# A change to a kernel

A Trainium2 kernel in raw Bass. Each change is traced through the code before it is run; then its result is given, and at the end why.

## The inputs

From the reference program:

~~~python
kernel_name = 'mk_metaformer_d1_conv_nchw512_r4_dc0041'
~~~

The reference program's inputs, by name, type and shape:

~~~text
x: float32 [16, 128, 28, 28]
L0_conv_dw_w: float32 [128, 1, 3, 3]
L0_conv_dw_b: float32 [128]
L0_conv_bn1_g: float32 [128]
L0_conv_bn1_b: float32 [128]
L0_conv_bn1_m: float32 [128]
L0_conv_bn1_v: float32 [128]
L0_conv_pw_w: float32 [128, 128, 1, 1]
L0_conv_pw_b: float32 [128]
L0_conv_bn2_g: float32 [128]
L0_conv_bn2_b: float32 [128]
L0_conv_bn2_m: float32 [128]
L0_conv_bn2_v: float32 [128]
L0_ffn_Wr: float32 [128, 8]
L0_ffn_W1: float32 [8, 128, 512]
L0_ffn_b1: float32 [8, 512]
L0_ffn_W2: float32 [8, 512, 128]
L0_ffn_b2: float32 [8, 128]
~~~

## The kernel

This version passes the check below. Parts that the changes do not touch are left out, as marked.

~~~python
from contextlib import ExitStack
import concourse.bass as bass
from concourse import mybir
ALU = mybir.AluOpType
ACT = mybir.ActivationFunctionType
AX_X = mybir.AxisListType.X
F32 = mybir.dt.float32
F16 = mybir.dt.float16
I32 = mybir.dt.int32
U32 = mybir.dt.uint32
ds = bass.ds
B, C, H, W = 16, 128, 28, 28
HW = H * W
P = 112
TPI = HW // P
TILES = B * TPI
N = B * HW
E, F, CAP = 8, 512, 1024
SB = CAP // 128
# ... lines 20 to 22 left out
HALF = HW // 2
LINES = H // 2
PW = W + 2
HS = CAP // 2
HC = C // 2
# ... lines 28 to 38 left out
LIMIT = float(CAP - B * OFFSET)
UNROLL = 5
BUFS = 4
ENDS = 4
SECOND = E // 2
# ... lines 44 to 49 stand in the diff
            step(pair, u)
    with eng.Fori(LOOP_FIRST, LOOP_END) as pair:
        for u in range(2):
            step(pair, u)
# ... lines 54 to 59 left out
    img, use = pair * 2 + o, pair + o // 2
    active = not isinstance(pair, int) or 0 <= img < B
    return active, img, o % 2, use
def since(number, first):
    return not isinstance(number, int) or number >= first
def build(nc, x, dw_w, dw_b, bn1_g, bn1_b, bn1_m, bn1_v, pw_w, pw_b, bn2_g, bn2_b, bn2_m, bn2_v,
# ... lines 66 to 70 left out
    with ExitStack() as ctx:
        def sb(name, shape, dt=F32):
            return ctx.enter_context(nc.sbuf_tensor(name, shape, dt))
        def sem(name):
            return ctx.enter_context(nc.semaphore(name))
        def pair_of(name):
            return [sem(f"{name}{q}") for q in range(2)]
# ... lines 78 to 81 left out
        rows_t = rows_dram.rearrange("(p i t) c -> p i t c", p=P, t=TPI)
        y_t = y_dram.rearrange("(p i t) c -> p i t c", p=P, t=TPI)
        psA, psB, psC, psD = (ctx.enter_context(nc.psum_tensor(f"ps{n}", [128, 2, 512], F32)) for n in "ABCD")
# ... lines 85 to 91 stand in the diff
        part_i = sb("part_i", [P, 3], I32)
        tile_col = sb("tile_col", [P, 1])
        slot_row = sb("slot_row", [P, CAP], F16)
        slot_col = sb("slot_col", [128, SB])
# ... lines 96 to 128 left out
        logits = sb("logits", [P, TILES * E])
# ... lines 130 to 135 left out
        mcol = sb("mcol", [128, 1])
# ... lines 137 to 139 left out
        sign_sum = sb("sign_sum", [128, 4], F16)
        same16 = sb("same16", [128, 128], F16)
        half_same = sb("half_same", [128, 128], F16)
# ... lines 143 to 145 left out
        lacking = sb("lacking", [128, 4])
        cnt = sb("cnt", [128, 4], F16)
        tcol = sb("tcol", [128, 4])
# ... lines 149 to 160 stand in the diff
        s_from = sb("s_from", [P, CAP], F16)
        s_to = sb("s_to", [P, CAP], F16)
        s_in = sb("s_in", [P, CAP], F16)
        s_cmp = sb("s_cmp", [128, SB, P])
        s_p = sb("s_p", [128, SB])
        slot_idx = sb("slot_idx", [128, E, SB], U32)
        w1 = sb("w1", [128, 2, F])
        w2 = sb("w2", [128, 2, FT * C])
        picked = sb("picked", [128, 2, SB, ROW])
        picked_in = [picked[:, 0, :, :], picked[:, 1, :, :]] + [
            spare[:, :, :].rearrange("s q n -> s (q n)")[:, 0:SB * ROW].rearrange("s (b r) -> s b r", r=ROW)
# ... lines 172 to 177 left out
        y_sum = sb("y_sum", [128, SB, C])
        gate_e = sb("gate_e", [128, SB])
        gate = sb("gate", [128, SB])
        y_rows = sb("y_rows", [128, 2, SB, C])
# ... lines 182 to 193 left out
        hidden_bank = [psB[:, 0, :], psB[:, 1, :], psC[:, 0, :], psC[:, 1, :]]
        last_logits = psC[0:P, 0, 0:TPI * E].rearrange("p (t e) -> p t e", e=E)
        row_logits = row_tiles[:, TPI, 0:TPI * E].rearrange("p (t e) -> p t e", e=E)
        s_ident, s_avg = sem("ident_ready"), sem("avg_ready")
        s_prm, s_w = sem("params_loaded"), sem("weights_loaded")
        s_cz, s_const = sem("eps_ready"), sem("consts_ready")
        s_setup, s_tiny, s_bnv, s_bns, s_wps, s_wsb = (sem(n) for n in (
            "setup_ready", "setup_math", "bn_var", "bn_std", "weights_turned", "weights_ready"))
        s_xin, s_xres = pair_of("x_in_loaded"), pair_of("x_res_loaded")
        s_t1, s_m1, s_std1, s_n1 = (sem(n) for n in ("ln_tokens", "ln_stats", "ln_std", "ln_normed"))
        s_ma, s_mb, s_mom, s_inv, s_sc = (sem(n) for n in ("sums_ready", "squares_ready", "moments", "inverses", "scales"))
        s_t2, s_pad, s_conv, s_taken, s_tap, s_h1, s_sg1, s_kp1, s_wm = (sem(n) for n in (
            "ln_channels", "padded", "conv_sums", "conv_taken", "taps_added", "act1_ready", "act1_signs", "keep1_ready", "pw_masked_ready"))
        s_pw, s_h2, s_sg2, s_kp2, s_x1 = (sem(n) for n in (
# ... lines 208 to 210 left out
        s_t3, s_m3, s_std3, s_n3, s_rl = (sem(n) for n in (
            "row_tokens", "row_stats", "row_std", "rows_taken", "row_logits"))
        s_rows = pair_of("rows_stored")
        s_yz, s_lz = sem("y_zeroed"), sem("late_y_zeroed")
        s_yf = [sem(f"first_y_loaded{k}") for k in range(B)]
        s_fd, s_fk = sem("first_y_turned"), sem("first_y_added")
# ... lines 217 to 224 stand in the diff
        s_pt, s_ptc, s_l1, s_gelu, s_l2, s_yb, s_yr = (sem(n) for n in (
            "picked_turned", "picked_T_ready", "hidden_sums", "hidden_ready", "out_sums", "out_biased", "out_rows"))
        s_b2 = sem("b2_loaded")
        s_ge, s_gt = sem("gate_exp"), sem("gate_ready")
        s_yl = [sem(f"late_y_loaded{k}") for k in range(B)]
        s_fo = [sem(f"out_stored{k}") for k in range(ENDS)]
        s_ft, s_fa = sem("final_turned"), sem("final_added")
        s_tapn, s_sdi, s_pd, s_odd, s_sgn = (sem(n) for n in (
            "inner_taps", "search_inner", "slot_count", "odd_dist_ready", "signs_summed"))
        s_bits, s_nest, s_fit, s_end = (sem(n) for n in ("next_bits", "nested_ready", "fitting_ready", "search_end"))
        s_pool, s_act, s_pe = sem("pool_past_waits"), sem("act_past_waits"), sem("pe_past_waits")
        s_pn = sem("picked_normed")
        s_need, s_landed = sem("blocks_needed"), sem("last_blocks_landed")
        s_blk = [sem(f"last_block_scattered{b}") for b in range(SB)]
# ... lines 239 to 245 stand in the diff
                sp.dma_start(x_in[:, q:q + 1, :], x_d[:, ds(img, 1), :]).then_inc(s_xin[q], 16)
            load_x(0, 0)
            for n, src in enumerate((bn1_g, bn1_b, bn1_m, bn1_v, bn2_g, bn2_b, bn2_m, bn2_v, dw_b, pw_b)):
                sp.dma_start(prm[:, n:n + 1], src.rearrange("(c a) -> c a", a=1)).then_inc(s_prm, 16)
            taps_d = dw_w.rearrange("c a h w -> c (a h w)")
            sp.dma_start(taps_w[:, :], taps_d).then_inc(s_prm, 16)
            sp.dma_start(taps_turned[0:HC, :], taps_d[HC:C, :]).then_inc(s_prm, 16)
            sp.dma_start(taps_turned[HC:C, :], taps_d[0:HC, :]).then_inc(s_prm, 16)
            load_x(1, 1)
            def store_rows(img, q):
                sp.wait_ge(s_rl, img + 1)
                sp.dma_start(rows_t[:, ds(img, 1), :, :].rearrange("p i t c -> p (i t) c"),
                             rows[:, q, :].rearrange("p (t c) -> p t c", c=ROW)).then_inc(s_rows[q], 16)
            def step(pair, u):
# ... lines 260 to 263 left out
                if on:
                    sp.wait_ge(s_pad, img * 2 + 2)
                    for to, of in ((0, HC), (HC, 0)):
                        sp.dma_start(x_turned[to:to + HC, q, :], x_pad[of:of + HC, q, LINES * PW:LINES * PW + LOWER])\
# ... lines 268 to 277 left out
                if on:
                    if since(img, 2):
                        sp.wait_ge(s_x1, img - 1)
                    sp.dma_start(x_res[:, q:q + 1, :], x_d[:, ds(img, 1), :]).then_inc(s_xres[q], 16)
                    if isinstance(img, int) and img == 0:
                        sp.wait_ge(s_const, 1)
                    sp.dma_start(y_t[:, ds(img, 1), :, :].rearrange("p i t c -> p (i t) c"),
                                 zero_rows.rearrange("p (t c) -> p t c", c=C)).then_inc(s_yz, 16)
            steps(sp, step)
            for img in range(B - 3, B):
                store_rows(img, img % 2)
            def load_w(e, q):
                sp.dma_start(w1[:, q:q + 1, :], w1_d[:, ds(e, 1), :]).then_inc(s_w1[q], 16)
                sp.dma_start(w2[:, q, :].rearrange("p (t d) -> p t d", d=C),
                             w2_d[:, ds(e, 1), :, :].rearrange("p e t d -> p (e t) d")).then_inc(s_w2[q], 16)
            load_w(0, 0)
            sp.dma_start(b2_rows[:, :, :], b2.rearrange("(a e) d -> a e d", a=1).to_broadcast([128, E, C])).then_inc(s_b2, 16)
            load_w(1, 1)
            for img in range(B):
                sp.dma_start(late_t[:, ds(img, 1), :, :].rearrange("p i t c -> p (i t) c"),
                             zero_rows.rearrange("p (t c) -> p t c", c=C)).then_inc(s_lz, 16)
            def load_first(img):
                sp.dma_start(sums_in[img].rearrange("p (t c) -> p t c", c=C),
                             y_t[:, ds(img, 1), :, :].rearrange("p i t c -> p (i t) c")).then_inc(s_yf[img], 16)
            for e in range(2, E - 1):
                sp.wait_ge(s_l2, (e - 1) * 2)
# ... lines 304 to 310 stand in the diff
            for img in range(B):
                load_first(img)
            sp.wait_ge(s_l2, (E - 2) * 2)
            load_w(E - 1, (E - 1) % 2)
            sp.wait_ge(s_sca[0], 16 * SB * E // 2)
            sp.wait_ge(s_sca[1], 16 * SB * (E // 2 - 1))
            sp.wait_ge(s_need, 2)
            def load_late(img):
                sp.wait_ge(s_fd, 2 * img + 2)
                at = LAST_TILES + img
                sp.wait_ge(s_landed, sp.value_load(need[at:at + 1, 0:1], min_val=1, max_val=SB))
                sp.dma_start(sums_in[img].rearrange("p (t c) -> p t c", c=C),
                             late_t[:, ds(img, 1), :, :].rearrange("p i t c -> p (i t) c")).then_inc(s_yl[img], 16)
            for img in range(B):
                load_late(img)
                if img >= B - STORED_BY_SP:
                    stored = img - (B - STORED_BY_SP)
                    sp.wait_ge(s_fa, stored + 1)
                    sp.dma_start(out_d[:, ds(stored, 1), :], o_img[stored % ENDS]).then_inc(s_fo[stored % ENDS], 16)
            sp.wait_ge(s_landed, SB)
            for k in range(ENDS):
                sp.wait_ge(s_fo[k], 16 * B // ENDS)
# ... lines 333 to 335 left out
        def _(pool):
# ... lines 337 to 340 left out
            nc.gpsimd.affine_select(out=ident[:, :], in_=ident[:, :], compare_op=ALU.not_equal, fill=1.0,
# ... lines 342 to 356 left out
            nc.gpsimd.iota(slot_row[:, :], pattern=[[1, CAP]], base=0, channel_multiplier=0,
                           allow_small_or_imprecise_dtypes=True)
            nc.gpsimd.iota(slot_col[:, :], pattern=[[128, SB]], base=0, channel_multiplier=1,
                           allow_small_or_imprecise_dtypes=True).then_inc(s_const, 1)
            def gather(e, half):
                k = e % BUFS
# ... lines 363 to 371 stand in the diff
                    ).then_inc(s_gat[half][k], 16)
            def scatter(e):
                q = e % 2
                if e == SECOND:
                    pool.wait_ge(s_lz, 16 * B)
                elif e >= 1:
                    pool.wait_ge(s_sca[1 - q], (e + 1) // 2 * (16 * SB))
                if e == SECOND + 1:
                    pool.wait_ge(s_sca[q], SECOND // 2 * (16 * SB))
                sums = y_dram if e < SECOND else late_dram
                for b in range(SB):
# ... lines 383 to 385 left out
                    at = bass.IndirectOffsetOnAxis(ap=slot_idx[:, e, b:b + 1], axis=0)
                    if e == E - 1:
                        nc.gpsimd.indirect_dma_start(out=sums, out_offset=at, in_=y_rows[:, q, b, :],
                                                     in_offset=None, compute_op=ALU.add).then_inc(s_blk[b], 16)
                    elif e in (0, SECOND):
                        nc.gpsimd.indirect_dma_start(out=sums, out_offset=at, in_=y_rows[:, q, b, :],
                                                     in_offset=None).then_inc(s_sca[q], 16)
# ... lines 393 to 398 stand in the diff
            for e in range(3):
                gather(e, 0)
                gather(e, 1)
# ... lines 402 to 419 left out
        def _(act):
# ... lines 421 to 432 left out
            def step(pair, u):
# ... lines 434 to 441 left out
                if on1:
                    nc.scalar.activation(ln_sm[:, 4, :], ln_sm[:, 3, :], ACT.Sqrt, bias=eps_c[0:P, :],
                                         scale=1.0 / C).then_inc(s_std1, 1)
                if on6:
                    nc.scalar.activation(row_sm[:, 4, :], row_sm[:, 3, :], ACT.Sqrt, bias=eps_t[0:P, :],
                                         scale=1.0 / C).then_inc(s_std3, 1)
# ... lines 448 to 459 left out
                if on1:
# ... lines 461 to 463 left out
                    for tiles in BANK_TILES:
                        for t in tiles:
                            ins = nc.scalar.activation(ln_tok[:, q1, t * C:(t + 1) * C], ln_tiles[:, t, :], ACT.Identity,
# ... lines 467 to 505 left out
            nc.scalar.activation(row_sm[:, 4, :], row_sm[:, 3, :], ACT.Sqrt, bias=eps_t[0:P, :],
                                 scale=1.0 / C).then_inc(s_std3, 1)
            copy_rows(LAST_BUT_ONE, LAST_BUT_ONE % 2, LAST_BUT_ONE // 2)
            act.wait_ge(s_mom, B + 4)
            nc.scalar.activation(sm[:, 4, :], sm[:, 3, :], ACT.Sqrt, bias=eps_t[0:P, :],
                                 scale=1.0 / C).then_inc(s_std3, 1)
            act.wait_ge(s_lg, 1)
            copy_rows(LAST, LAST % 2, LAST // 2, last_logits)
            def count_signs(r, last=False):
                act.wait_ge(s_cand, r + 1)
                for column, lo in ((3, 0),) if last else ((3, 0), (2, HALF)):
                    value = 0 if last else column
                    ins = nc.scalar.activation(signs[:, lo:HW] if column == 3 else signs2[:, :], odd_dist[:, lo:HW].bitcast(F32),
                                               ACT.Sign, bias=cand[:, value:value + 1].bitcast(F32), scale=-1.0,
                                               accum_out=sign_sum[:, column:column + 1])
                ins.then_inc(s_sgn, 1)
            def take_logits(a):
                act.wait_ge(s_ltt, a + 1)
                nc.scalar.activation(logits_T[:, a * 4 * P:(a + 1) * 4 * P], psD[0:P, a, 0:4 * P],
                                     ACT.Copy).then_inc(s_ltc, 1)
            nc.scalar.activation(warm[:, 0:1], eps_c[:, :], ACT.Exp)
            act.wait_ge(s_odd, 1)
            for k in range(UNROLL):
# ... lines 529 to 534 stand in the diff
            with act.Fori(1, (ROUNDS - 1) // UNROLL) as turn:
                for k in range(UNROLL):
                    count_signs(turn * UNROLL + k)
            count_signs(ROUNDS - 1, True)
            def take_turned(e, h):
                act.wait_ge(s_pt, e * 2 + h + 1)
                nc.scalar.activation(picked_T[:, h * HS:(h + 1) * HS], psA[:, h, :], ACT.Copy).then_inc(s_ptc, 1)
            def gate_exps(e):
                for h in range(2):
                    act.wait_ge(s_gat[h][e % BUFS], e // BUFS * (8 * SB) + 8 * SB)
# ... lines 545 to 547 left out
                nc.scalar.activation(gate_e[:, :], picked_in[e % BUFS][:, :, C + e:C + e + 1].rearrange("s b a -> s (b a)"),
                                     ACT.Exp, bias=neg_max[:, ds(e, 1)]).then_inc(s_ge, 1)
            def last_gate_exps(h):
                e = E - 1
                act.wait_ge(s_gat[h][e % BUFS], e // BUFS * (8 * SB) + 8 * SB)
# ... lines 553 to 566 left out
            def expert(e):
# ... lines 568 to 588 left out
                elif e < E - 2:
                    for h in range(2):
                        take_turned(e + 1, h)
# ... lines 592 to 598 stand in the diff
            for b in range(SB):
                act.wait_ge(s_blk[b], 16)
                act.sem_inc(s_landed, 1)
            for img in range(STORED_BY_SP, B):
                act.wait_ge(s_fa, img + 1)
                act.dma_start(out_d[:, ds(img, 1), :], o_img[img % ENDS]).then_inc(s_fo[img % ENDS], 16)
        @block.tensor
        def _(pe):
            pe.wait_ge(s_ident, 1)
            def turn_weights():
                pe.wait_ge(s_avg, 1)
                pe.wait_ge(s_w, 48)
                nc.tensor.transpose(psD[:, 0, 0:128], pw_raw[:, :], ident[:, :])
                nc.tensor.transpose(psD[:, 0, 128:128 + E * FT], b1_raw[:, :], ident[0:E * FT, 0:E * FT])
                nc.tensor.matmul(psD[:, 0, 384:384 + E], avg[:, :], wr_raw[:, :], start=True, stop=True).then_inc(s_wps, 1)
            def conv_taps(img, q, use):
# ... lines 615 to 621 left out
                for n in range(PE_TAPS):
                    dy, dx = TAPS[n]
                    for half, weights, lines in ((0, tap_diag, x_pad_v), (1, tap_turned, x_turned_v)):
                        for row in range(2):
                            of = slice(row * HC, row * HC + HC)
                            col = row if half == 0 else 1 - row
                            ins = nc.tensor.matmul(psC[col * HC:col * HC + HC, half, 0:HALF].rearrange("c (h w) -> c h w", w=W),
# ... lines 629 to 631 left out
            def step(pair, u):
# ... lines 633 to 636 left out
                if on:
# ... lines 638 to 641 left out
                    for a, tiles in enumerate(BANK_TILES):
                        pe.wait_ge(s_n1, img * 2 + a + 1)
                        for t in tiles:
                            ins = nc.tensor.transpose(psB[:, a, (t % 4) * P:(t % 4 + 1) * P],
# ... lines 646 to 659 left out
                if on:
                    pe.wait_ge(s_xin[q], use * 16 + 16)
                    for a, tiles in enumerate(BANK_TILES):
                        if since(img, 1):
                            pe.wait_ge(s_n1, img * 2 + a - 1)
                        for t in tiles:
                            ins = nc.tensor.transpose(ln_tiles[:, t, :], x_in[:, q, t * P:(t + 1) * P], ident[:, :])
# ... lines 667 to 676 left out
            def turn_rows(img, q, logits_to=row_logits):
                pe.wait_ge(s_x1, img + 1)
                for t in range(TPI):
                    ins = nc.tensor.transpose(row_tiles[:, t, :], x1[:, q, t * P:(t + 1) * P], ident[:, :])
                    if t == BANK_TILES[0][-1]:
                        ins.then_inc(s_t3, 1)
                if isinstance(img, int) and img == LAST:
                    ins.then_inc(s_lx, 1)
                for t in range(TPI):
                    ins = nc.tensor.matmul(logits_to[:, t, :], x1[:, q, t * P:(t + 1) * P], wr_c[:, :],
                                           start=True, stop=True)
                ins.then_inc(s_t3, 1)
            steps(pe, step)
# ... lines 690 to 696 left out
            for t in range(TPI):
                ins = nc.tensor.transpose(psA[:, t // 4, (t % 4) * P:(t % 4 + 1) * P], by_tile[:, t, :], ident[0:P, 0:P])
            ins.then_inc(s_sp, 1)
            pe.wait_ge(s_sd, 1)
            nc.tensor.transpose(psB[0:1, 0, 0:128], bmax[:, 0:1], ident[:, :]).then_inc(s_sp, 1)
            pe.wait_ge(s_sd, 2)
            nc.tensor.transpose(psB[:, 0, 128:129], mrow[:, 2, :], ident[0:1, 0:1]).then_inc(s_sp, 1)
            pe.wait_ge(s_n3, B)
            by_expert = logits[:, :].rearrange("p (k e) -> p e k", e=E)
            for a in range(2):
# ... lines 707 to 712 stand in the diff
                pe.wait_ge(s_cnt, r + 1)
                nc.tensor.matmul(psA[:, 0, 0:4], same16[:, :], cnt[:, :], start=False, stop=True).then_inc(s_tot, 1)
            with pe.Fori(0, (ROUNDS - 1) // UNROLL) as turn:
                for k in range(UNROLL):
                    totals(turn * UNROLL + k)
# ... lines 718 to 742 stand in the diff
                pe.wait_ge(s_pn, e * 2 + h + 1)
                for b in range(4):
                    ins = nc.tensor.transpose(psA[:, h, b * 128:(b + 1) * 128], picked_in[e % BUFS][:, h * 4 + b, 0:C], ident[:, :])
                ins.then_inc(s_pt, 1)
# ... lines 747 to 753 stand in the diff
                pe.wait_ge(s_ptc, e * 2 + h + 1)
                for f in some:
                    if h == 1:
# ... lines 757 to 762 left out
                    nc.tensor.matmul(hidden_bank[f], w1[:, q, f * 128:(f + 1) * 128], picked_T[:, h * HS:(h + 1) * HS],
# ... lines 764 to 766 left out
            def down(e, q, h):
                first = isinstance(e, int) and e in (0, E - 1) and h == 0
                pe.wait_ge(s_gelu, e * (2 * FT) + FT if first else e * (2 * FT) + (FT + 3 + h))
                for b in range(4):
                    lo = h * HS + b * 128
                    for f in range(FT):
                        ins = nc.tensor.matmul((psA if first else psC)[:, h, b * C:(b + 1) * C], hid[:, f, lo:lo + 128],
# ... lines 774 to 783 stand in the diff
                hidden(0, 0, 0, {2: slot_ranks})
                turn_picked(0, 1)
                hidden(0, 0, 1, {}, range(2))
# ... lines 787 to 791 left out
                slot_ranks(3)
                for h in range(2):
                    turn_picked(1, h)
            def expert(e, q, use, ahead, another):
                pe.wait_ge(s_w1[q], use * 16 + 16)
                for h in range(2):
                    slot_work = ({2: first_ties}, {1: slot_ranks})[h] if ahead else {}
# ... lines 799 to 805 left out
            def turn_first(img):
                region = fold_regions[img % 2]
                pe.wait_ge(s_yf[img], 16)
                for a, tiles in enumerate(BANK_TILES):
                    if img >= 2:
                        pe.wait_ge(s_fk, img * 2 + a - 3)
                    for t in tiles:
                        ins = nc.tensor.transpose(region[:, a, (t % 4) * P:(t % 4 + 1) * P],
                                                  sums_in[img][:, t * C:(t + 1) * C], ident[0:P, 0:P])
# ... lines 815 to 821 stand in the diff
                pe.wait_ge(s_fk, 2 * FOLD_SPOTS[0].stop)
                hidden(e, q, 0, {})
                pe.wait_ge(s_w2[q], use * 16 + 16)
# ... lines 825 to 841 left out
            for img in range(B):
# ... lines 843 to 845 left out
                for t in range(TPI):
                    ins = nc.tensor.transpose(end_regions[img % ENDS][:, t // 4, (t % 4) * P:(t % 4 + 1) * P],
# ... lines 848 to 850 left out
        def _(dve):
            def stats(img):
                for a, tiles in enumerate(BANK_TILES):
                    dve.wait_ge(s_t1, img * 2 + a + 1)
                    for t in tiles:
                        ins = nc.vector.bn_stats(st[:, t, :], ln_tiles[:, t, :])
                ins.then_inc(s_m1, 1)
            def row_stats(img, q):
                dve.wait_ge(s_n3, img + 1)
                for t in range(TPI):
                    ins = nc.vector.bn_stats(st[:, TPI + t, :], rows_v[:, q, t, 0:C])
# ... lines 862 to 896 left out
            def first_tap(img, q, h):
# ... lines 898 to 900 left out
                ins = tap(q, 0, h, True).then_inc(s_taken, 1)
# ... lines 902 to 1010 left out
            def last_rows():
                third, second, last = LAST - 2, LAST_BUT_ONE, LAST
                number = B + 2
# ... lines 1014 to 1025 left out
                for t in BANK_TILES[1]:
                    ins = nc.vector.bn_stats(st[:, TPI + t, :], row_tiles[:, t, :])
# ... lines 1028 to 1060 left out
            nc.vector.tensor_scalar(dist[:, 4 * P:HW], lb, mcol[:, :], -1.0, ALU.subtract, ALU.mult).then_inc(s_sd, 1)
            dve.wait_ge(s_sd, 3)
            nc.vector.tensor_scalar(odd_dist[:, :], dist[:, :].bitcast(I32), 1, None, ALU.bitwise_or).then_inc(s_odd, 1)
            def count(column, value, n, offset):
                return nc.vector.tensor_scalar(junk[:, column, 0:n], dist[:, 0:n], value.bitcast(F32), -offset, ALU.is_lt, ALU.add,
                                               accum_out=cnt[:, column:column + 1])
            sums = psA[:, 0, 0:4]
            def search_round(r):
# ... lines 1069 to 1072 left out
                nc.vector.tensor_tensor(nested[:, :, :], cand[:, :].unsqueeze(1).to_broadcast([128, 4, 4]),
                                        round_bits[:, :].unsqueeze(2).to_broadcast([128, 4, 4]), ALU.bitwise_or).then_inc(s_nest, 1)
                dve.wait_ge(s_nest, r + 1)
                dve.wait_ge(s_tot, r + 1)
                nc.vector.scalar_tensor_tensor(fitting[:, :, :], sums.unsqueeze(1).to_broadcast([128, 4, 4]), LIMIT,
                                               nested[:, :, :].bitcast(F32), ALU.is_lt, ALU.mult).then_inc(s_fit, 1)
                nc.vector.tensor_scalar(round_bits[:, :], round_bits[:, :], 2, None, ALU.logical_shift_right).then_inc(s_bits, 1)
                dve.wait_ge(s_fit, r + 1)
                nc.vector.reduce_max(cand[:, :].bitcast(F32), fitting[:, :, :], AX_X).then_inc(s_cand, 1)
            with dve.Fori(0, (ROUNDS - 1) // UNROLL) as turn:
                for k in range(UNROLL):
# ... lines 1084 to 1090 stand in the diff
            nc.vector.scalar_tensor_tensor(fitting[:, 0, 0:1], psA[:, 0, 1:2], LIMIT, cand[:, 2:3].bitcast(F32),
                                           ALU.is_lt, ALU.mult).then_inc(s_end, 1)
            dve.wait_ge(s_end, 1)
            nc.vector.scalar_tensor_tensor(lacking[:, 0:1], lacking[:, 1:2], 0.0, lacking[:, 3:4], ALU.is_le, ALU.mult)\
                .then_inc(s_end, 1)
            dve.wait_ge(s_end, 2)
# ... lines 1097 to 1156 stand in the diff
                for b in range(4 * h, 4 * h + 4):
                    row = picked_in[k][:, b, :]
# ... lines 1159 to 1169 stand in the diff
            norm_picked(0, 1)
            slots_c(2)
            slots_d(2)
            def bias_out(e, h):
                dve.wait_ge(s_l2, e * 2 + h + 1)
                sums = psA if isinstance(e, int) and e in (0, E - 1) and h == 0 else psC
                nc.vector.tensor_tensor(y_sum[:, 4 * h:4 * h + 4, :], sums[:, h, :].rearrange("s (b d) -> s b d", d=C),
                                        b2_rows[:, ds(e, 1), :].to_broadcast([128, 4, C]), ALU.add).then_inc(s_yb, 1)
            def weigh(e, q, use, h):
                dve.wait_ge(s_gt, e + 1 + (h if e == E - 1 else 0))
                dve.wait_ge(s_yb, e * 2 + h + 1)
                if since(e, 2):
                    dve.wait_ge(s_sca[q], use * (16 * SB))
                nc.vector.tensor_tensor(y_rows[:, q, 4 * h:4 * h + 4, :], y_sum[:, 4 * h:4 * h + 4, :],
                                        gate[:, 4 * h:4 * h + 4].unsqueeze(2).to_broadcast([128, 4, C]), ALU.mult).then_inc(s_yr, 1)
            def expert(e, q, use, ahead):
# ... lines 1186 to 1188 left out
                if ahead:
                    slots_a(e + 3)
                    slots_b(e + 3)
# ... lines 1192 to 1245 left out
            for img in range(B):
# ... lines 1247 to 1250 left out
                for a, (lo, n) in enumerate(((0, 4 * P), (4 * P, 3 * P))):
                    ins = nc.vector.tensor_tensor(o_img[k][:, 0, lo:lo + n], end_regions[k][:, a, 0:n],
# ... lines 1253 to 1276 left out
~~~

## The check

Each version is built for the chip and then run in the instruction-level simulator with its race detector on. The run must end, and the outputs must be finite and agree with the reference within bounds. A version can fail by a data race, a semaphore race, a deadlock, NaN or inf, wrong values, a read of memory that it has not written, or a refusal by the build. The simulator fills memory that was never written with NaN and refuses most reads of bytes that still belong to an earlier tile.

## Change 1, to the kernel above

~~~diff
--- before.py
+++ after.py
@@ -44,6 +44,16 @@
 FOLD_SPOTS = (range(0, 4), range(4, 10), range(10, B))
 STORED_BY_SP = 8
 LAST_TILES = (TPI - 1) * B
+HALVES = ((0, 4), (4, 8))
+FIRST_PIECES = ((0, 1), (1, 4), (4, 8))
+def pieces(e):
+    return FIRST_PIECES if e == 0 else HALVES
+def pieces_before(e):
+    return sum(len(pieces(k)) for k in range(e))
+def found(e, half):
+    return pieces_before(e) + len(pieces(e)) - 1 + half
+def slot_steps(e):
+    return e * 6 + pieces_before(e)
 def steps(eng, step):
     for pair in range(LOOP_FIRST):
         for u in range(2):
@@ -85,7 +95,7 @@
         ident = sb("ident", [128, 128])
         ones = sb("ones", [128, 128])
         avg = sb("avg", [128, 128])
-        before = sb("before", [P, P])
+        before = sb("before", [P, P], F16)
         same_expert = sb("same_expert", [128, 128])
         mod_i = sb("mod_i", [128, 128], I32)
         tile_row = sb("tile_row", [P, P])
@@ -149,12 +159,11 @@
         bc = sb("bc", [128, 4, E])
         neg_max = sb("neg_max", [128, E])
         logits_T = sb("logits_T", [P, E * P])
-        s_d = sb("s_d", [P, P])
         s_lt = sb("s_lt", [P, P])
         s_eq = sb("s_eq", [P, P])
-        s_run = sb("s_run", [P, 2, P])
+        s_run = sb("s_run", [P, 2, P], F16)
         s_tie = sb("s_tie", [P, P])
-        s_ahead = sb("s_ahead", [P, 2])
+        top = sb("top", [128, E])
         s_edge = sb("s_edge", [P, 2])
         need = sb("need", [P, 1], I32)
         s_abs = sb("s_abs", [P, P + 1], F16)
@@ -217,8 +226,8 @@
         s_sp, s_sd, s_se, s_cand, s_cnt, s_tot, s_rnd = (sem(n) for n in (
             "search_turned", "search_math", "exps_summed", "candidates", "counted", "totals", "rounds"))
         s_ltt, s_ltc = sem("logits_turned"), sem("logits_T_ready")
-        s_tie1, s_pm, s_own, s_g, s_idx = (sem(n) for n in (
-            "ties_before", "slot_math", "tile_ranks_ready", "slot_ranks", "slots_found"))
+        s_dist, s_tie1, s_pm, s_own, s_g, s_idx = (sem(n) for n in (
+            "slot_distances", "ties_before", "slot_math", "tile_ranks_ready", "slot_ranks", "slots_found"))
         s_gat = [[sem(f"rows_gathered_h{h}_{k}") for k in range(BUFS)] for h in range(2)]
         s_sca = pair_of("rows_scattered")
         s_w1, s_w2 = pair_of("w1_loaded"), pair_of("w2_loaded")
@@ -239,7 +248,6 @@
         s_lg, s_lx = sem("last_logits"), sem("last_rows_turned")
         ctx.enter_context(nc.allow_low_precision(reason="a partition's counts are whole numbers up to HW: fp16 holds them exactly"))
         block = ctx.enter_context(nc.Block())
-        PM = 10
         @block.sync
         def _(sp):
             def load_x(img, q):
@@ -304,7 +312,7 @@
                 load_w(e, e % 2)
             for q in range(2):
                 sp.wait_ge(s_sca[q], 16 * SB * SECOND // 2)
-            sp.wait_ge(s_idx, 2 * E)
+            sp.wait_ge(s_idx, pieces_before(E))
             for q in range(2):
                 sp.wait_ge(s_rows[q], 16 * B // 2)
                 sp.wait_ge(s_x1c[q], 16 * B // 2)
@@ -363,9 +371,11 @@
                 if e >= BUFS and half == 0:
                     pool.wait_ge(s_pt, (e - BUFS) * 2 + 2)
                     pool.wait_ge(s_ge, e - BUFS + 1)
-                pool.wait_ge(s_idx, e * 2 + (half + 1))
+                pool.wait_ge(s_idx, pieces_before(e) + 1 if e == 0 and half == 0 else found(e, half))
                 pool.sem_inc(s_pool, 1)
                 for b in range(4 * half, 4 * half + 4):
+                    if (e, b) == (0, 1):
+                        pool.wait_ge(s_idx, found(e, half))
                     nc.gpsimd.indirect_dma_start(
                         out=picked_in[k][:, b, :], out_offset=None, in_=rows_dram,
                         in_offset=bass.IndirectOffsetOnAxis(ap=slot_idx[:, e, b:b + 1], axis=0),
@@ -393,6 +403,10 @@
                     else:
                         nc.gpsimd.indirect_dma_start(out=sums, out_offset=at, in_=y_rows[:, q, b, :],
                                                      in_offset=None, compute_op=ALU.add).then_inc(s_sca[q], 16)
+            pool.wait_ge(s_ltc, 3)
+            by_expert = logits_T[:, :].rearrange("p (e k) -> p e k", e=E)
+            nc.gpsimd.tensor_tensor(by_expert, top[0:P, :].unsqueeze(2).to_broadcast([P, E, P]), by_expert, ALU.subtract)\
+                .then_inc(s_dist, 1)
             for q in range(2):
                 pool.wait_ge(s_rows[q], 16 * B // 2)
             pool.wait_ge(s_yz, 16 * B)
@@ -529,6 +543,10 @@
                 count_signs(k)
                 if k < 2:
                     take_logits(k)
+                if k == 3:
+                    act.wait_ge(s_sp, 4)
+                    nc.scalar.activation(neg_max[:, :], psB[:, 0, 256:256 + E], ACT.Copy, scale=-1.0)
+                    nc.scalar.activation(top[:, :], psB[:, 0, 256:256 + E], ACT.Copy).then_inc(s_ltc, 1)
                 if k == 2:
                     act.wait_ge(s_sd, 3)
                     nc.scalar.activation(exps[:, :], dist[:, :], ACT.Exp, scale=-1.0, accum_out=zsum[:, :]).then_inc(s_se, 1)
@@ -592,7 +610,6 @@
                     gate_exps(e + 1)
                     load_gelu()
             load_gelu()
-            act.wait_ge(s_sd, 8)
             act.wait_ge(s_lz, 16 * B)
             for e in range(E):
                 expert(e)
@@ -707,6 +724,10 @@
                 for e in range(4 * a, 4 * a + 4):
                     ins = nc.tensor.transpose(psD[0:P, a, (e % 4) * P:(e % 4 + 1) * P], by_expert[:, e, :], ident[0:P, 0:P])
                 ins.then_inc(s_ltt, 1)
+            def spread(n, column):
+                return nc.tensor.transpose(psB[:, 0, n * 128:(n + 1) * 128], column.to_broadcast([128, 128]), ident[:, :])
+            pe.wait_ge(s_sd, 3)
+            spread(2, mcol[:, :]).then_inc(s_sp, 1)
             def totals(r):
                 pe.wait_ge(s_sgn, r + 1)
                 nc.tensor.matmul(psA[:, 0, 0:4], half_same[:, :], sign_sum[:, :], start=True, stop=False)
@@ -718,25 +739,20 @@
             pe.wait_ge(s_se, 1)
             nc.tensor.matmul(psB[:, 1, 0:1], same_expert[:, :], zsum[:, :], start=True, stop=True).then_inc(s_sp, 1)
             totals(ROUNDS - 1)
-            def spread(n, column):
-                return nc.tensor.transpose(psB[:, 0, n * 128:(n + 1) * 128], column.to_broadcast([128, 128]), ident[:, :])
-            pe.wait_ge(s_sd, 4)
-            spread(2, mcol[:, :])
+            pe.wait_ge(s_sd, 6)
             spread(3, tcol[:, 3:4])
-            pe.wait_ge(s_sd, 6)
             spread(0, tcol[:, 0:1])
             spread(1, tcol[:, 1:2]).then_inc(s_sp, 1)
             def ties(e):
-                pe.wait_ge(s_pm, e * PM + 4)
+                pe.wait_ge(s_pm, slot_steps(e) + 3)
                 nc.tensor.matmul(psD[0:P, 0, 120:122], before[:, :], s_run[:, :, P - 1], start=True, stop=True).then_inc(s_tie1, 1)
             def slot_ranks(e):
-                for b in range(SB):
-                    if b % 4 == 0:
-                        pe.wait_ge(s_own, e * 2 + (b // 4 + 1))
-                    ins = nc.tensor.matmul(psD[:, b // 4, (b % 4) * 128:(b % 4) * 128 + P + 1], s_in[:, b * 128:(b + 1) * 128],
-                                           s_abs[:, :], start=True, stop=True)
-                    if b % 4 == 3:
-                        ins.then_inc(s_g, 1)
+                for number, (lo, hi) in enumerate(pieces(e)):
+                    pe.wait_ge(s_own, pieces_before(e) + number + 1)
+                    for b in range(lo, hi):
+                        to = psA[:, 1, 0:P + 1] if (e, b) == (0, 0) else psD[:, b // 4, (b % 4) * 128:(b % 4) * 128 + P + 1]
+                        ins = nc.tensor.matmul(to, s_in[:, b * 128:(b + 1) * 128], s_abs[:, :], start=True, stop=True)
+                    ins.then_inc(s_g, 1)
             def turn_picked(e, h):
                 if e == 1:
                     pe.wait_ge(s_yb, 1)
@@ -747,7 +763,7 @@
             pe.wait_ge(s_ltc, 2)
             for e in range(2):
                 if e:
-                    pe.wait_ge(s_idx, e * 2)
+                    pe.wait_ge(s_idx, pieces_before(e))
                 ties(e)
                 slot_ranks(e)
             def hidden(e, q, h, after, some=range(FT)):
@@ -774,10 +790,10 @@
                                                w2[:, q, f * C:(f + 1) * C], start=(f == 0), stop=(f == FT - 1))
                 ins.then_inc(s_l2, 1)
             def first_ties(e):
-                pe.wait_ge(s_idx, e * 2)
+                pe.wait_ge(s_idx, pieces_before(e))
                 ties(e)
             def first_expert():
-                pe.wait_ge(s_idx, 4)
+                pe.wait_ge(s_idx, pieces_before(2))
                 ties(2)
                 turn_picked(0, 0)
                 pe.wait_ge(s_w1[0], 16)
@@ -815,7 +831,7 @@
                     ins.then_inc(s_fd, 1)
             def last_expert(e, q, use):
                 pe.wait_ge(s_w1[q], use * 16 + 16)
-                pe.wait_ge(s_idx, E * 2)
+                pe.wait_ge(s_idx, pieces_before(E))
                 for img in FOLD_SPOTS[0]:
                     turn_first(img)
                 turn_picked(e, 0)
@@ -1084,7 +1100,7 @@
                     search_round(turn * UNROLL + k)
             dve.wait_ge(s_cand, ROUNDS)
             count(1, cand[:, 2:3], HW, OFFSET).then_inc(s_cnt, 1)
-            dve.wait_ge(s_sp, 4)
+            dve.wait_ge(s_sp, 5)
             nc.vector.reciprocal(tcol[:, 3:4], psB[:, 1, 0:1]).then_inc(s_sd, 1)
             dve.wait_ge(s_tot, ROUNDS)
             nc.vector.tensor_scalar(lacking[:, 1:4], psA[:, 0, 1:4], -1.0, LIMIT, ALU.mult, ALU.add).then_inc(s_end, 1)
@@ -1097,60 +1113,64 @@
             nc.vector.tensor_tensor(tcol[:, 0:1], fitting[:, 0, 0:1], cand[:, 0:1].bitcast(F32), ALU.max).then_inc(s_sd, 1)
             dve.wait_ge(s_end, 3)
             nc.vector.tensor_tensor(tcol[:, 1:2], lacking[:, 0:1], lacking[:, 1:2], ALU.max).then_inc(s_sd, 1)
-            dve.wait_ge(s_sp, 5)
+            dve.wait_ge(s_sp, 6)
             nc.vector.tensor_copy(bc[:, :, :], psB[:, 0, :].rearrange("p (n k) -> p n k", n=4)[:, :, 0:E]).then_inc(s_sd, 1)
             dve.wait_ge(s_sd, 7)
-            nc.vector.tensor_scalar(neg_max[:, :], bc[:, 2, :], -1.0, None, ALU.mult).then_inc(s_sd, 1)
-            dve.wait_ge(s_ltc, 2)
+            dve.wait_ge(s_dist, 1)
             def col(n, e):
                 return bc[0:P, n, ds(e, 1)]
             def slots_a(e):
-                nc.vector.tensor_scalar(s_d[:, :], logits_T[:, ds(e * P, P)], col(2, e), -1.0, ALU.subtract, ALU.mult)\
-                    .then_inc(s_pm, 1)
-                dve.wait_ge(s_pm, e * PM + 1)
-                nc.vector.tensor_scalar(s_eq[:, :], s_d[:, :], col(0, e), None, ALU.is_equal).then_inc(s_pm, 1)
-                nc.vector.tensor_scalar(s_lt[:, :], s_d[:, :], col(0, e), None, ALU.is_lt).then_inc(s_pm, 1)
-                dve.wait_ge(s_pm, e * PM + 2)
+                distances, steps = logits_T[:, ds(e * P, P)], slot_steps(e)
+                nc.vector.tensor_scalar(s_eq[:, :], distances, col(0, e), None, ALU.is_equal).then_inc(s_pm, 1)
+                nc.vector.tensor_scalar(s_lt[:, :], distances, col(0, e), None, ALU.is_lt).then_inc(s_pm, 1)
+                dve.wait_ge(s_pm, steps + 1)
                 nc.vector.tensor_tensor_scan(s_run[:, 1, :], ones[0:P, 0:P], s_eq[:, :], 0.0, ALU.mult, ALU.add)
-                dve.wait_ge(s_pm, e * PM + 3)
+                dve.wait_ge(s_pm, steps + 2)
                 nc.vector.tensor_tensor_scan(s_run[:, 0, :], ones[0:P, 0:P], s_lt[:, :], 0.0, ALU.mult, ALU.add).then_inc(s_pm, 1)
+            less_ahead, ties_ahead = psD[0:P, 0, 120:121], psD[0:P, 0, 121:122]
             def slots_b(e):
+                steps = slot_steps(e)
                 dve.wait_ge(s_tie1, e + 1)
-                nc.vector.tensor_copy(s_ahead[:, :], psD[0:P, 0, 120:122]).then_inc(s_pm, 1)
-                dve.wait_ge(s_pm, e * PM + 5)
-                nc.vector.tensor_scalar(s_tie[:, :], s_run[:, 1, :], s_ahead[:, 1:2], col(1, e), ALU.add, ALU.min).then_inc(s_pm, 1)
-                nc.vector.tensor_scalar(s_edge[:, 0:1], s_ahead[:, 1:2], col(1, e), s_ahead[:, 0:1], ALU.min, ALU.add).then_inc(s_pm, 1)
-                dve.wait_ge(s_pm, e * PM + 6)
-                nc.vector.scalar_tensor_tensor(s_edge[:, 1:2], s_run[:, 0, P - 1:P], s_ahead[:, 0:1], s_tie[:, P - 1:P],
+                nc.vector.tensor_scalar(s_tie[:, :], s_run[:, 1, :], ties_ahead, col(1, e), ALU.add, ALU.min).then_inc(s_pm, 1)
+                nc.vector.tensor_scalar(s_edge[:, 0:1], ties_ahead, col(1, e), less_ahead, ALU.min, ALU.add).then_inc(s_pm, 1)
+                dve.wait_ge(s_pm, steps + 4)
+                nc.vector.scalar_tensor_tensor(s_edge[:, 1:2], s_run[:, 0, P - 1:P], less_ahead, s_tie[:, P - 1:P],
                                                ALU.add, ALU.add).then_inc(s_pm, 1)
-                nc.vector.scalar_tensor_tensor(s_abs[:, 0:P], s_run[:, 0, :], s_ahead[:, 0:1], s_tie[:, :], ALU.add, ALU.add)
+                nc.vector.scalar_tensor_tensor(s_abs[:, 0:P], s_run[:, 0, :], less_ahead, s_tie[:, :], ALU.add, ALU.add)
             def blocks_needed(e):
                 last = slice(LAST_TILES, P)
-                dve.wait_ge(s_pm, e * PM + 8)
+                dve.wait_ge(s_pm, slot_steps(e) + 6)
                 nc.vector.tensor_scalar(need[last, :], s_edge[last, 1:2], 1.0, 127.0, ALU.max, ALU.add).then_inc(s_need, 1)
                 dve.wait_ge(s_need, 1)
                 nc.vector.tensor_scalar(need[last, :], need[last, :], 7, None, ALU.logical_shift_right).then_inc(s_need, 1)
+            def slots_in(e, number):
+                lo, hi = pieces(e)[number]
+                slots, steps = slice(lo * 128, hi * 128), slot_steps(e)
+                dve.wait_ge(s_pm, steps + 5)
+                nc.vector.tensor_scalar(s_from[:, slots], slot_row[:, slots], s_edge[:, 0:1], None, ALU.is_ge)
+                dve.wait_ge(s_pm, steps + 6)
+                nc.vector.tensor_scalar(s_to[:, slots], slot_row[:, slots], s_edge[:, 1:2], None, ALU.is_lt).then_inc(s_pm, 1)
+                dve.wait_ge(s_pm, steps + 7 + number)
+                nc.vector.tensor_tensor(s_in[:, slots], s_from[:, slots], s_to[:, slots], ALU.mult).then_inc(s_own, 1)
+            def slots_out(e, number):
+                lo, hi = pieces(e)[number]
+                ranks = (psA if (e, number) == (0, 0) else psD)[:, :, :].rearrange("p a (b k) -> p (a b) k", k=128)
+                ranks = ranks[:, 4:5, :] if (e, number) == (0, 0) else ranks[:, lo:hi, :]
+                blocks, done = slice(lo, hi), (pieces_before(e) + number) * 2
+                dve.wait_ge(s_g, pieces_before(e) + number + 1)
+                nc.vector.tensor_tensor(s_cmp[:, blocks, :], ranks[:, :, 0:P],
+                                        slot_col[:, blocks].unsqueeze(2).to_broadcast([128, hi - lo, P]), ALU.is_le).then_inc(s_pd, 1)
+                dve.wait_ge(s_pd, done + 1)
+                nc.vector.reduce_sum(s_p[:, blocks], s_cmp[:, blocks, :], AX_X).then_inc(s_pd, 1)
+                dve.wait_ge(s_pd, done + 2)
+                nc.vector.scalar_tensor_tensor(slot_idx[:, e, blocks], s_p[:, blocks], float(TILES), ranks[:, :, P],
+                                               ALU.mult, ALU.add).then_inc(s_idx, 1)
             def slots_c(e):
-                for h in range(2):
-                    slots = slice(h * HS, h * HS + HS)
-                    dve.wait_ge(s_pm, e * PM + 7)
-                    nc.vector.tensor_scalar(s_from[:, slots], slot_row[:, slots], s_edge[:, 0:1], None, ALU.is_ge)
-                    dve.wait_ge(s_pm, e * PM + 8)
-                    nc.vector.tensor_scalar(s_to[:, slots], slot_row[:, slots], s_edge[:, 1:2], None, ALU.is_lt).then_inc(s_pm, 1)
-                    dve.wait_ge(s_pm, e * PM + 9 + h)
-                    nc.vector.tensor_tensor(s_in[:, slots], s_from[:, slots], s_to[:, slots], ALU.mult).then_inc(s_own, 1)
+                for number in range(len(pieces(e))):
+                    slots_in(e, number)
             def slots_d(e):
-                ranks = psD[:, :, :].rearrange("p a (b k) -> p (a b) k", k=128)
-                for h in range(2):
-                    blocks = slice(4 * h, 4 * h + 4)
-                    dve.wait_ge(s_g, e * 2 + h + 1)
-                    nc.vector.tensor_tensor(s_cmp[:, blocks, :], ranks[:, blocks, 0:P],
-                                            slot_col[:, blocks].unsqueeze(2).to_broadcast([128, 4, P]), ALU.is_le).then_inc(s_pd, 1)
-                    dve.wait_ge(s_pd, e * 4 + 2 * h + 1)
-                    nc.vector.reduce_sum(s_p[:, blocks], s_cmp[:, blocks, :], AX_X).then_inc(s_pd, 1)
-                    dve.wait_ge(s_pd, e * 4 + 2 * h + 2)
-                    nc.vector.scalar_tensor_tensor(slot_idx[:, e, blocks], s_p[:, blocks], float(TILES), ranks[:, blocks, P],
-                                                   ALU.mult, ALU.add).then_inc(s_idx, 1)
+                for number in range(len(pieces(e))):
+                    slots_out(e, number)
             def norm_picked(e, h):
                 k = e % BUFS
                 dve.wait_ge(s_gat[h][k], e // BUFS * (8 * SB) + 8 * SB)
@@ -1159,11 +1179,18 @@
                     ins = nc.vector.tensor_scalar(row[:, 0:C], row[:, 0:C], row[:, INV:INV + 1], row[:, SHIFT:SHIFT + 1],
                                                   ALU.mult, ALU.add)
                 ins.then_inc(s_pn, 1)
-            for e in range(2):
-                slots_a(e)
-                slots_b(e)
-                slots_c(e)
-                slots_d(e)
+            slots_a(0)
+            slots_b(0)
+            slots_in(0, 0)
+            slots_in(0, 1)
+            slots_out(0, 0)
+            slots_in(0, 2)
+            slots_out(0, 1)
+            slots_out(0, 2)
+            slots_a(1)
+            slots_b(1)
+            slots_c(1)
+            slots_d(1)
             norm_picked(0, 0)
             slots_a(2)
             slots_b(2)
~~~

### Trace

1. Hunks in order.
 - Helpers `HALVES`, `FIRST_PIECES`, `pieces`, `pieces_before`, `found`, `slot_steps`.
 - `before` and `s_run` become F16. `s_d` and `s_ahead` go; `top` [128, 8] F32 and semaphore `s_dist` arrive; `PM` goes.
 - SP waits `s_idx` at `pieces_before(E)`.
 - Pool `gather` waits by piece, with an extra wait at (e, b) = (0, 1). Pool also gains an in-place subtract on `logits_T`.
 - ACT at k == 3 writes `neg_max` and `top` from psB bank 0; its wait on `s_sd` 8 goes.
 - PE's `spread(2)` moves ahead of the search; `slot_ranks` goes by piece, with block 0 of expert 0 in psA bank 1.
 - DVE: `s_sp` thresholds 4→5 and 5→6; `slots_a/b/c/d` are rewritten, with PSUM pointer scalars; expert 0 is interleaved.

2. Piece arithmetic. `pieces_before`: 0→0, 1→3, 2→5, 3→7, 8→17. `s_idx` rises once per `slots_out`: 3 for expert 0 and 2 for each of the seven others, 17 in all, as SP and `last_expert` wait. `found(0,0)` = 0+3-1+0 = 2 and `found(0,1)` = 3; `found(1,0)` = 4, `found(1,1)` = 5; `found(7,1)` = 15+1+1 = 17. Gather (0,0) waits 1 for block 0, then 2 before b = 1. Blocks 1 to 3 are piece 1, so each offset column is written before its gather.

3. `s_pm` counts. `slots_a` gives eq, lt and one scan: 3. `slots_b` gives tie (4), edge 0 (5), edge 1 (6). Each `slots_in` gives one. Per expert that is 6 + pieces, which is `slot_steps`: e=0→0, e=1→9, e=2→17, e=7→57. The wait `steps + 7 + number` for number 0, 1, 2 meets exactly that piece's `s_to`, and the uncounted `s_from` stands before it on the same queue. `blocks_needed` waits +6, which is edge 1. The `s_tie` readers wait +4, which is the tie instruction. The first scan, `s_run[:, 1, :]`, has no increment, but `slots_b` waits `s_tie1`, and PE raises that only after `s_pm` +3, carried by the later DVE scan.

4. Does the expert 0 interleave deadlock? DVE issues in(0), in(1), out(0), in(2), out(1), out(2). PE needs `s_own` 1, 2, 3. out(0) needs `s_g` 1, raised after `s_own` 1. out(1) needs `s_g` 2, raised after `s_own` 2, already issued. out(2) needs `s_own` 3, given before out(1). `s_pd` thresholds run 1,2 / 3,4 / 5,6, then expert 1 from 7. No cycle.

5. PSUM banks for those matmuls. The skill page on PSUM says two engines on one bank and quadrant at once collide, reads included.
 - Piece 0 goes to psA bank 1; DVE reads it as `ranks[:, 4:5, :]`, and index 4 of (a b) is a=1, b=0, so the view is right.
 - Piece 1 fills psD bank 0 while DVE reads psA; piece 2 fills psD bank 1 while DVE reads psD bank 0. All are apart.
 - Block 0 would occupy columns 0..112, and ties sit at 120..121.
 - `ties(1)` waits `s_idx` 3, after every read of psD.
 - `turn_picked(0, 1)` rewrites psA bank 1 only after `s_pn` 2, later on DVE than out(0,0).

6. `slots_b` now reads psD bank 0 directly through `less_ahead` and `ties_ahead`. Could `slot_ranks` write that bank meanwhile? Its first matmul waits `s_own` from `slots_in`, and DVE issues that after the last reader, `s_abs`. The queue is strict FIFO, and the `s_in` multiply itself waits on `s_to`, so the readers precede the increment. The same edge covers `s_abs` as matmul input. Between `ties(e)` and `slot_ranks(e)` PE's printed work goes to psA, psB and psC.

7. Operand legality. In `s_edge[:, 0:1]` one tensor input is in PSUM and the scalars are `col(1, e)` in SBUF and `less_ahead` in PSUM. The PSUM page limits tensor inputs to one from PSUM and does not count pointer scalars; both scalars are fp32, as two scalars of one instruction must be. `s_abs` and edge 1 have no PSUM tensor input. `s_run` holds counts up to 112, exact in fp16, and the ties matmul has fp16 on both sides. `allow_low_precision` is entered. The lines that fill `before` are left out.

8. `spread(2)` moved. PE waits `s_sd` 3, the second `dist` instruction, which reads `mcol`, so `mcol` is final and DVE has read psB column 128. Its increment makes `s_sp` 4, after by_tile 1, bmax 2 and mrow 3. The zsum matmul makes 5, matching DVE's reciprocal wait; the last spreads make 6, matching the copy to `bc`. `s_sd` then runs reciprocal 4, tcol 5 and 6, `bc` 7. PE's single wait of 6 covers `tcol[:, 3:4]`, at 4. The only printed wait at 8 was removed.

9. ACT at k == 3 reads psB bank 0. Does PE write there too soon? The next writers are spreads 3, 0, 1, after `totals(ROUNDS - 1)`, which waits for `s_sgn` from an ACT instruction issued later than both copies. zsum uses bank 1, and totals use psA bank 0. Columns 256..263 hold `mcol` of partitions 0..7, the bytes that `bc[:, 2, :]` takes, so `top` and `neg_max` keep the old values. `UNROLL` is 5, so k = 3 occurs. PE's `s_sp` 4 needs no act of round 4 or later: no cycle.

10. Pool subtract. It waits `s_ltc` 3: two `take_logits` and then `top`, in ACT order, so all of `logits_T` and `top` is written. `top - logits` equals the former `(logits - top) * -1` in fp32, and matches the way `dist` was formed, so the equality with `tcol` holds. Columns e*112..e*112+111 agree between `take_logits`, the `(e k)` view and `ds(e * P, P)`. All operands are in SBUF, as GpSimd requires; each core works its own partitions. DVE waits `s_dist` 1 before `slots_a(0)`.

11. Is `neg_max` ordered for `gate_exps` once the wait on 8 is gone? The Trainium skill's VectorE page warns that same-engine order alone is not a read-after-write guard, and its case includes a ScalarE result as the next `scale`. Here `gate_exps` waits `s_gat`, which follows Pool's gather, after Pool waited `s_ltc` 3, raised by the copy that follows `neg_max` on ACT. The chain is closed by semaphores.

12. Could a register loop variable reach `range(e)` in `pieces_before`? `picked_in[e % BUFS]` and `s_gat[half][k]` index Python lists with the same e, and ACT's `for e in range(E)` is unrolled. The callers in PE and DVE are partly left out, but `expert` handles list-indexed semaphores.

13. Weighing. No count disagrees, and no bank is shared unordered. The riskiest new access is the direct PSUM scalar read in `slots_b`, closed by `pe.wait_ge(s_own, pieces_before(e) + number + 1)`. What stays unseen is the construction of `before` in F16 and any leftover use of a removed name. The forecast is a pass.

Verdict before the run: it passes the check (chance of passing: 86 in 100).

### Result

The version passed the check. It also gave the right result on a Trainium2 chip.

## Why change 1 passed

A near version failed with a data race:

~~~text
PsumBankConflict: PSUM bank conflict (core 0): PE WRITE(psD) and the earlier DVE READ(psD) both use PSUM bank 6, partitions 0-31, and nothing orders them: the earlier instruction is DVE instruction #683 and engine PE is only synchronized with DVE instructions through #682.
Prior Instruction I-4859 : DVE TensorTensor wait:S[slot_ranks]>=1 out=[dt.float32@s_cmp_set:[[896, 128], [1, 112]]] in=[dt.float32@psD_set:[[1024, 128], [1, 112]], dt.float32@slot_col_set:[[8, 128], [1, 1], [0, 112]]] op=AluOpType.is_le  update:S[slot_count]++1
[cut]
~~~

From that version to this one:

~~~diff
--- before.py
+++ after.py
@@ -751,6 +751,6 @@
                     pe.wait_ge(s_own, pieces_before(e) + number + 1)
                     for b in range(lo, hi):
-                        ins = nc.tensor.matmul(psD[:, b // 4, (b % 4) * 128:(b % 4) * 128 + P + 1], s_in[:, b * 128:(b + 1) * 128],
-                                               s_abs[:, :], start=True, stop=True)
+                        to = psA[:, 1, 0:P + 1] if (e, b) == (0, 0) else psD[:, b // 4, (b % 4) * 128:(b % 4) * 128 + P + 1]
+                        ins = nc.tensor.matmul(to, s_in[:, b * 128:(b + 1) * 128], s_abs[:, :], start=True, stop=True)
                     ins.then_inc(s_g, 1)
             def turn_picked(e, h):
@@ -1154,14 +1154,15 @@
                 nc.vector.tensor_tensor(s_in[:, slots], s_from[:, slots], s_to[:, slots], ALU.mult).then_inc(s_own, 1)
             def slots_out(e, number):
-                ranks = psD[:, :, :].rearrange("p a (b k) -> p (a b) k", k=128)
                 lo, hi = pieces(e)[number]
+                ranks = (psA if (e, number) == (0, 0) else psD)[:, :, :].rearrange("p a (b k) -> p (a b) k", k=128)
+                ranks = ranks[:, 4:5, :] if (e, number) == (0, 0) else ranks[:, lo:hi, :]
                 blocks, done = slice(lo, hi), (pieces_before(e) + number) * 2
                 dve.wait_ge(s_g, pieces_before(e) + number + 1)
-                nc.vector.tensor_tensor(s_cmp[:, blocks, :], ranks[:, blocks, 0:P],
+                nc.vector.tensor_tensor(s_cmp[:, blocks, :], ranks[:, :, 0:P],
                                         slot_col[:, blocks].unsqueeze(2).to_broadcast([128, hi - lo, P]), ALU.is_le).then_inc(s_pd, 1)
                 dve.wait_ge(s_pd, done + 1)
                 nc.vector.reduce_sum(s_p[:, blocks], s_cmp[:, blocks, :], AX_X).then_inc(s_pd, 1)
                 dve.wait_ge(s_pd, done + 2)
-                nc.vector.scalar_tensor_tensor(slot_idx[:, e, blocks], s_p[:, blocks], float(TILES), ranks[:, blocks, P],
+                nc.vector.scalar_tensor_tensor(slot_idx[:, e, blocks], s_p[:, blocks], float(TILES), ranks[:, :, P],
                                                ALU.mult, ALU.add).then_inc(s_idx, 1)
             def slots_c(e):
~~~

It holds because block 0 of expert 0 has its own bank. DVE issues `slots_in(0, 1)` before `slots_out(0, 0)`, so `s_own` reaches 2 and PE may write piece 1, blocks 1 to 3, which go to bank 0 of `psD`, while DVE still compares block 0. PE's only wait there is `pe.wait_ge(s_own, pieces_before(e) + number + 1)`, and nothing makes it wait for that compare.

The near version put block 0 in `psD` as well. Its message names the earlier DVE read #683, an `is_le` TensorTensor waiting for `slot_ranks>=1`, which is the first instruction of `slots_out(0, 0)`. PE was synchronized only through #682, likely the `s_in` multiply of piece 1. The PE write is likely a piece 1 matmul. Bank 6 is bank 0 of `psD` if psA to psD lie in order.

Here `to = psA[:, 1, 0:P + 1] if (e, b) == (0, 0)` and `ranks[:, 4:5, :]` move write and read together to bank 1 of `psA`. Piece 2 then fills bank 1 of `psD` while DVE reads bank 0.

The deciding rule is the PSUM page's: two engines may not access one bank and quadrant at once, at any address. The message applies it.

The trace in hindsight. The forecast was right. Step 5 decided it: it ran the pieces against the banks, found psA bank 1, psD bank 0 and psD bank 1 apart, and checked the view index 4. Step 13 ranked the scalar read in `slots_b` as riskiest; the near version's race sat in step 5's place instead. No step's conclusion is false, though step 7 words one rule too narrowly: two pointer scalars of one instruction must share a dtype, which need not be fp32. Steps 7, 12 and 13 left doubts on left-out lines: the filling of `before`, the callers of `expert`, leftover removed names. The simulator pass and the right result on the chip settle these for this version.

To carry over. When a stage is cut into pieces so that one engine fills the next piece while another reads the last, check for each adjacent pair that the PSUM banks differ or that the writer waits for the reader; disjoint columns in one bank do not suffice.
